# A change to a kernel

A Trainium2 kernel in raw Bass. Each change is traced through the code before it is run; then its result is given, and at the end why.

## The inputs

The reference program's inputs, by name, type and shape:

~~~text
x: float32 [4, 1024, 256]
ctx_768: float32 [4, 77, 192]
L0_xattn_Wq: float32 [256, 512]
L0_xattn_Wk: float32 [192, 512]
L0_xattn_Wv: float32 [192, 512]
L0_xattn_Wo: float32 [512, 256]
L0_xattn_bo: float32 [256]
L0_ffn_gate_w: float32 [256, 8]
L0_ffn_w1: float32 [8, 256, 1024]
L0_ffn_b1: float32 [8, 1024]
L0_ffn_w2: float32 [8, 1024, 256]
L0_ffn_b2: float32 [8, 256]
L1_xattn_Wq: float32 [256, 1024]
L1_xattn_Wk: float32 [192, 1024]
L1_xattn_Wv: float32 [192, 1024]
L1_xattn_Wo: float32 [1024, 256]
L1_xattn_bo: float32 [256]
L1_ffn_Wg: float32 [256, 16]
L1_ffn_bg: float32 [16]
L1_ffn_w1: float32 [16, 256, 256]
L1_ffn_b1: float32 [16, 1]
L1_ffn_w2: float32 [16, 256, 256]
L1_ffn_b2: float32 [16, 1]
L1_ffn_w3: float32 [16, 256, 256]
L1_ffn_b3: float32 [16, 1]
~~~

## The kernel

This version passes the check below. Parts that the changes do not touch are left out, as marked.

~~~python
from contextlib import ExitStack
import concourse.bass as bass
from concourse import mybir
F32 = mybir.dt.float32
F32R = mybir.dt.float32r
U32 = mybir.dt.uint32
ALU = mybir.AluOpType
ACT = mybir.ActivationFunctionType
AX_X = mybir.AxisListType.X
P = 128
B, S, D = 4, 1024, 256
KD = D // P
NT = S // P
NC, DC = 77, 192
CH = DC // 2
DH = 64
GH = 8
GP = GH // 2
GW = GH * NC
HALF = GW // 2
NCH = -(-GW // P)
PW = NCH * P
E0, F0, TOPK0 = 8, 1024, 2
FT = F0 // P
CHK = 512
NCK = S // CHK
# ... lines 27 to 31 left out
LOWEST = -3.0e38
class Program:
    def __init__(self, nc, ctx):
        self.nc, self.ctx = nc, ctx
        self.bank = [ctx.enter_context(nc.psum_tensor(f"bank{i}", [P, 512], F32)) for i in range(8)]
        self.x = self.sb("x_res", [P, B * NT, D])
        self.mean = self.sb("mean", [P, B * NT])
        self.rstd = self.sb("rstd", [P, B * NT])
# ... lines 40 to 43 left out
        self.stage = self.sb("stage", [P, STAGE])
        pairs = [heads // 2 for heads in HEADS]
# ... lines 46 to 52 stand in the diff
        engine.wait_ge(sem, value)
        spare = self.carry[:, self.carries:self.carries + 1]
        if engine is self.nc.vector:
            ins = engine.memset(spare, 0.0)
        else:
            ins = engine.tensor_tensor(spare, self.one[:], self.one[:], ALU.mult)
        self.carries += 1
        return ins
# ... lines 61 to 64 left out
    def sb(self, name, shape, dt=F32):
        return self.ctx.enter_context(self.nc.sbuf_tensor(name, shape, dt))
    def sem(self, name):
        return self.ctx.enter_context(self.nc.semaphore(name))
def attention_phase(pr, name, heads, kT, vT, bo_in, load=None):
    nc = pr.nc
    groups = heads // GH
    pairs = heads // 2
    bodies = B * groups // 2
    UB = 2 * NT
    PREPS = NT * (2 // groups)
# ... lines 76 to 81 stand in the diff
        p, t = divmod(kk, NT)
        return ((it + shift) * 2 + p if groups == 1 else it + shift), p, t
# ... lines 84 to 87 left out
    with ExitStack() as ctx:
        def sb(nm, shape, dt=F32):
            return ctx.enter_context(nc.sbuf_tensor(f"{n}.{nm}", shape, dt))
        def sem(nm):
            return pr.sem(f"{n}_{nm}")
        layer = HEADS.index(heads)
# ... lines 94 to 100 stand in the diff
        v_lo = sb("v_lo", [P, 2, NCH, D], F32R)
        xT_hi = sb("xT_hi", [P, KD, S], F32R)
        xT_lo = sb("xT_lo", [P, KD, S], F32R)
        ER = 4
        ex = sb("ex", [P, ER, PW])
        pT = sb("pT", [P, 2, PW])
        pT_hi = sb("pT_hi", [P, 2, PW], F32R)
        pT_lo = sb("pT_lo", [P, 2, PW], F32R)
# ... lines 109 to 113 left out
        mv = sb("mv", [P, 2, NT, 2])
# ... lines 115 to 130 stand in the diff
        sc_done, max_done, sub_done = sem("scores_done"), sem("max_done"), sem("sub_done")
# ... lines 132 to 138 stand in the diff
        bare_ve = sb("bare_ve", [P, B, NT])
        bare_stats_done, bare_mv_done, bare_ve_done = sem("bare_stats_done"), sem("bare_mv_done"), sem("bare_ve_done")
        if load:
# ... lines 142 to 146 left out
        CPB = 4
# ... lines 148 to 157 left out
        FIRST_USES = [("setup", 0, j) for j in range(SETUP)] + [("prep", k) for k in range(AHEAD)]
        PER_BODY = PREPS + 2 * SETUP
# ... lines 160 to 176 left out
                body(bodies - 1, first=False, last=True)
# ... lines 178 to 187 stand in the diff
        def first_preps():
            return [(at, use) for at, use in enumerate(FIRST_USES) if use[0] == "prep"]
# ... lines 190 to 200 stand in the diff
                    inside = [h for h in range(GP) if h * 2 * NC < (c + 1) * P and (h + 1) * 2 * NC > c * P]
                    for h in inside:
                        mm = pe.matmul(bank[:, bass.ts(c - c0, D)], vdiag[:, h * PW + c * P:h * PW + c * P + P],
                                       wo[:, g * GP + h, :], start=(h == inside[0]), stop=(h == inside[-1]))
            return mm
# ... lines 206 to 221 stand in the diff
                                     v_hi[:, p, c0:c0 + m, :].bitcast(F32).rearrange("p c d -> p (c d)"), ALU.subtract)
        def place_kv(dve, it, q, done):
            b, _, g = pass_of(it, q)
            pr.wait_apart(dve, misc_free, done + 1)
# ... lines 226 to 232 stand in the diff
            if j < 0:
                return range(0, NEXT // 2)
            return range(NEXT // 2 + j * NEXT // 2 // SETUP, NEXT // 2 + (j + 1) * NEXT // 2 // SETUP)
        def take_stats(dve, b, t):
            if load and t == 0:
                dve.wait_ge(batch_in[b], 16)
            dve.bn_stats(bare_stats[:, b, t, :], pr.x[:, b * NT + t, :]).then_inc(bare_stats_done, 1)
        def take_mean(dve, b):
# ... lines 241 to 245 left out
            dve.tensor_scalar(bare_ve[:, b, :], bare_mv[:, b, :, 1], EPS, None, ALU.add).then_inc(bare_ve_done, 1)
        def take_rstd(pool, b):
            pool.wait_ge(bare_ve_done, b + 1 - BARE)
            pool.tensor_tensor(pr.rstd[:, bass.ts(b, NT)], bare_ve[:, b, :], power[:], ALU.pow)
        with nc.Block() as block:
            @block.sync
            def _(sp):
                if load:
                    x_in, ident, ctxT_in, wk_in, wv_in, wqT_in, wo_in = load
                    def halves(w):
# ... lines 256 to 263 stand in the diff
                                           (pr.ident[:], ident, ident_in), batch(1),
                                           (w_next[:, 1], halves(wv_in[1]), next_in[1]), batch(2), batch(3)):
                        sp.dma_start(dst, src).then_inc(done, 16)
                sp.dma_start(bo[:], bo_in.to_broadcast([P, D])).then_inc(bo_read, 16)
                if load:
# ... lines 269 to 271 left out
            def _(pe):
                def project(dst, w, j):
                    for c in range(2):
                        mm = pe.matmul(dst[:, 0:B * NC], w[:, c, bass.ts(j, P)], cT[:, c, :], start=(c == 0), stop=(c == 1))
                    mm.then_inc(proj_done, 1)
                def project_next(j):
                    for m in next_of_setup(j):
                        half, mm = divmod(m, NEXT // 2)
                        if mm == 0:
                            pe.wait_ge(next_in[half], 16)
                        pe.wait_ge(proj_copied, OWN + m - 1)
                        project(pr.bank[2 + m % 2], w_next[:, half], mm)
                if load:
                    pe.wait_ge(proj_in, 48)
                    for j in range(OWN):
                        if j >= 4:
                            pe.wait_ge(proj_copied, j - 3)
                        project(pr.bank[j % 4], wk if j < pairs else wv, j % pairs)
                    project_next(-1)
# ... lines 291 to 297 stand in the diff
                        pe.wait_ge(misc_free, 2)
# ... lines 299 to 301 left out
            def _(act):
                def project_copy(n, m, bank):
                    act.wait_ge(proj_done, m + 1 + (OWN if n else 0))
                    kv, j = divmod(m, HEADS[n] // 2)
                    act.activation((pr.vT if kv else pr.kT)[n][:, j, :], bank[:, 0:B * NC], ACT.Copy).then_inc(proj_copied, 1)
                if load:
# ... lines 308 to 311 left out
                for j in range(SETUP):
                    act.wait_ge(misc_written, j + 1)
                    setup_hi(act, 0, first_bank[j], 0, j).then_inc(misc_hi, 1)
                    for m in next_of_setup(j):
# ... lines 316 to 322 stand in the diff
                dve.sem_inc(pT_copied, 1)
                dve.sem_inc(res_done, 1)
                dve.sem_inc(misc_free, 1)
                if load:
                    for b in range(BARE, LATE):
                        for t in range(NT):
# ... lines 329 to 336 stand in the diff
                ins.then_inc(vdiag_ready, 1)
                for j in range(SETUP):
                    dve.wait_ge(misc_hi, j + 1)
                    setup_lo(dve, 0, first_bank[j], 0, j).then_inc(misc_free, 1)
# ... lines 341 to 347 stand in the diff
                    pool.memset(pr.one[:], 1.0)
# ... lines 349 to 355 left out
        def _(pe):
            def prep(bank, k):
                for kd in range(KD):
                    mm = pe.transpose(bank[:, bass.ts(kd, P)], xn[:, k % 2, bass.ts(kd, P)], pr.ident[:])
                return mm
            def misc(it, at, use, bank=misc_bank):
                if use[0] == "prep":
                    pe.wait_ge(xn_ready, prep_count(it, use[1]) + 1)
                elif use[2] == 0:
                    pe.wait_ge(vdiag_ready, it * 2 + use[1] + 1)
# ... lines 366 to 403 left out
            def body(it, first, last):
                uses = numbered(it, last)
                done = len(FIRST_USES) + it * PER_BODY
                for k in range(STEPS if last else UB):
                    if k < UB:
# ... lines 409 to 413 left out
                        done = done + len(uses[k])
# ... lines 415 to 420 left out
        def _(act):
            def misc(it, at, use, bank=misc_bank):
                act.wait_ge(misc_written, at + 1)
                if use[0] == "prep":
                    t = use[1] % NT
                    ins = act.activation(xT_hi[:, :, bass.ts(t, P)], bank[:, 0:D].rearrange("p (c t) -> p c t", c=KD),
                                         ACT.Copy)
                else:
                    ins = setup_hi(act, it, bank, use[1], use[2])
                ins.then_inc(misc_hi, 1)
            def exp(it, k):
                u = it * UB + k
                act.wait_ge(sub_done, u + 3)
                act.activation(ex[:, k % ER, 0:GW], ex[:, k % ER, 0:GW], ACT.Exp).then_inc(exp_done, 1)
            def probT_copy(it, k):
# ... lines 436 to 438 left out
                for dst in (pT_hi, pT):
                    act.activation(dst[:, k % 2, 0:CPB * P], probT_bank[0][:], ACT.Copy)
                    ins = act.activation(dst[:, k % 2, CPB * P:PW], probT_bank[1][:, 0:PW - CPB * P], ACT.Copy)
                ins.then_inc(pT_copied, 1)
# ... lines 443 to 456 left out
        def _(dve):
            def misc(it, at, use, bank=misc_bank):
                if use[0] == "prep":
                    cols = bass.ts(use[1] % NT, P)
                    dve.wait_ge(misc_hi, at + 1)
                    ins = dve.tensor_tensor(xT_lo[:, :, cols], bank[:, 0:D].rearrange("p (c t) -> p c t", c=KD),
                                            xT_hi[:, :, cols].bitcast(F32), ALU.subtract)
                else:
                    dve.wait_ge(misc_hi, at + 1)
                    ins = setup_lo(dve, it, bank, use[1], use[2])
                ins.then_inc(misc_free, 1)
            def normalise(it, k, at):
                b, _, t = place(it, k)
                dve.wait_ge(misc_written, at)
                dve.tensor_scalar(xn[:, k % 2, :], pr.x[:, b * NT + t, :], pr.mean[:, bass.ds(b * NT + t, 1)],
                                  pr.rstd[:, bass.ds(b * NT + t, 1)], ALU.subtract, ALU.mult).then_inc(xn_ready, 1)
# ... lines 473 to 490 left out
            def exp_sum(it, k):
                u = it * UB + k
                dve.wait_ge(exp_done, u + 1)
                dve.tensor_reduce(sm[:, k % 2, :], ex[:, k % ER, 0:GW].rearrange("p (h j) -> p h j", h=GH),
                                  AX_X, ALU.add).then_inc(sum_done, 1)
# ... lines 496 to 499 left out
            def residual(it, k):
# ... lines 501 to 505 left out
                xt = pr.x[:, b * NT + t, :]
                dve.tensor_tensor(xt, xt, av_bank[:, 0:D], ALU.add).then_inc(res_done, 1)
# ... lines 508 to 510 left out
                b, _, t = place(it, k)
                dve.bn_stats(stats[:, t, :], pr.x[:, b * NT + t, :])
# ... lines 513 to 518 stand in the diff
                dve.tensor_scalar(ve[:, p, :], mv[:, p, :, 1], EPS, None, ALU.add).then_inc(ve_done, 1)
            for at, use in first_preps():
# ... lines 521 to 524 left out
            def body(it, first, last):
                uses = numbered(it, last)
                done = len(FIRST_USES) + it * PER_BODY
                for k in range(STEPS if last else UB):
# ... lines 529 to 555 left out
                    if k < UB:
                        score_sub(it, k)
# ... lines 558 to 563 stand in the diff
                                take_stats(dve, b, k)
                            if k == NT + b - LATE:
# ... lines 566 to 568 left out
        def _(pool):
            def normalise_probs(it, k):
                u = it * UB + k
                pool.wait_ge(rec_done, u + 1)
                e3 = ex[:, k % ER, 0:GW].rearrange("p (h j) -> p h j", h=GH)
                pool.tensor_tensor(e3, e3, rc[:, k % 2, :].unsqueeze(2).to_broadcast([P, GH, NC]),
                                   ALU.mult).then_inc(mul_done, 1)
# ... lines 576 to 580 left out
            def add_bo(it, k):
                b, _, t = place(it, k)
                pr.wait_apart(pool, xn_ready, prep_count(it, k) + 1)
                xt = pr.x[:, b * NT + t, :]
                pool.tensor_tensor(xt, xt, bo[:], ALU.add).then_inc(bo_added, 1)
            def rstd(it, k):
# ... lines 587 to 593 stand in the diff
                for k in range(STEPS if last else UB):
# ... lines 595 to 602 left out
                    if (k >= LAG_FIN or not first) and (groups == 1 or (k - LAG_FIN) % UB >= NT) and (k - LAG_FIN) % NT == NT - 1:
                        rstd(it, k - LAG_FIN)
            bodies_of(pool, body)
def ffn0_phase(pr, gate_in, iota_in, w1_in, b1_in, w2_in, b2_in, next_wqT_in, next_wo_in):
# ... lines 607 to 620 left out
    with ExitStack() as ctx:
        def sb(nm, shape, dt=F32):
            return ctx.enter_context(nc.sbuf_tensor(f"f0.{nm}", shape, dt))
        def sem(nm):
            return pr.sem(f"f0_{nm}")
# ... lines 626 to 637 left out
        ve = sb("ve", [P, NT])
        power = sb("power", [P, NT])
# ... lines 640 to 643 left out
        mr_sum = sb("mean_rstd_sum", [P, B])
# ... lines 645 to 651 stand in the diff
        lg = sb("logits", [P, B, E0])
# ... lines 653 to 659 left out
        pair = sb("pair", [P, B])
        rpair = sb("rpair", [P, B])
        hit = sb("hit", [P, B, TOPK0, E0])
# ... lines 663 to 669 stand in the diff
        exp_done, routed, comb_done = sem("exp_done"), sem("routed"), sem("comb_done")
# ... lines 671 to 679 left out
        stats_done, mv_done, ve_done, rstd_done = sem("stats_done"), sem("mv_done"), sem("ve_done"), sem("rstd_done")
# ... lines 681 to 689 left out
        def half_of(n, b):
            k = b - PARTS[n][0]
            return t_bank[k // 2][:, bass.ts(k % 2, D)]
# ... lines 693 to 718 left out
        def _(sp):
            sp.dma_start(gate[:], gate_in.rearrange("(c p) e -> p c e", p=P)).then_inc(const_in, 16)
            sp.dma_start(b2[:], b2_in).then_inc(const_in, 16)
            sp.dma_start(iota[:], iota_in).then_inc(const_in, 16)
# ... lines 723 to 739 left out
            for dst, src in zip(pr.query_weights(1), (next_wqT_in, next_wo_in)):
                sp.dma_start(dst, src.rearrange("(c p) n -> p c n", p=P)).then_inc(pr.weights_in[1], 16)
            sp.wait_ge(const_in, 48)
# ... lines 743 to 748 left out
        def _(pe):
# ... lines 750 to 783 left out
            def route(n, stage):
                lo, hi = PARTS[n]
                if stage == 0:
                    if n:
                        pe.wait_ge(bias_copied, n)
# ... lines 789 to 798 stand in the diff
                    pe.wait_ge(routed_copy, 3 * n + 1)
                    for b in range(lo, hi):
                        for kd in range(KD):
                            mm = pe.matmul(half_of(n, b)[:, bass.ts(kd, P)], row[:, place(b), bass.ts(kd, P)], ones_row[:],
                                           start=True, stop=True)
# ... lines 804 to 809 stand in the diff
                                           start=(kd == 0), stop=(kd == KD - 1))
                    mm.then_inc(routed_pe, 1)
            def weighted_b2(n, stage):
# ... lines 813 to 820 left out
                if stage == 1:
                    pe.wait_ge(combT_copied, n + 1)
# ... lines 823 to 829 stand in the diff
            pe.wait_ge(routed_copy, 3)
# ... lines 831 to 850 left out
        def _(act):
            def split_hi(b, piece):
# ... lines 853 to 859 left out
                act.activation(w_hi[:, g % JOBS, bass.ts(q, PIECE)], raw[:, bass.ts(q, PIECE)],
                               ACT.Copy).then_inc(raw_hi, 1)
            def prep(b, t):
                act.wait_ge(xT_written, b * NT + t + 1)
                act.activation(xT_hi[:, :, bass.ts(t % NT, P)],
                               t_bank[t % 2][:, 0:D].rearrange("p (c t) -> p c t", c=KD),
                               ACT.Copy).then_inc(xT_hi_done, 1)
# ... lines 867 to 873 left out
            def route(n, stage):
# ... lines 875 to 886 left out
                if stage == 2:
                    act.wait_ge(routed_pe, 3 * n + 3)
                    act.activation(lg[:, lo:hi, :].rearrange("p b e -> p (b e)"), t_bank[0][:, lo * E0:hi * E0],
                                   ACT.Copy).then_inc(routed_copy, 1)
# ... lines 891 to 920 left out
        def _(dve):
# ... lines 922 to 927 left out
            def normalise(b, t):
# ... lines 929 to 931 left out
                dve.tensor_scalar(xn[:, t % 2, :], pr.x[:, b * NT + t, :], pr.mean[:, col], pr.rstd[:, col],
                                  ALU.subtract, ALU.mult).then_inc(xn_ready, 1)
# ... lines 934 to 951 left out
            def residual(b, i):
# ... lines 953 to 955 left out
                for t in range(TPC):
                    tile = c * TPC + t + shift * NT
                    xt = pr.x[:, b * NT + tile, :]
# ... lines 959 to 962 left out
                    dve.scalar_tensor_tensor(out=xt, in0=y_of(i, t), scalar=pr.route_w[:, b + shift, j:j + 1], in1=xt,
                                             op0=ALU.mult, op1=ALU.add).then_inc(y_read, 1)
# ... lines 965 to 968 left out
            def batch_stats(b):
# ... lines 970 to 973 left out
                pr.wait_apart(dve, rstd_done, b + 1)
                dve.tensor_copy(pr.mean[:, bass.ts(b, NT)], mv[:, :, 0])
                dve.tensor_scalar(ve[:], mv[:, :, 1], EPS, None, ALU.add).then_inc(ve_done, 1)
            count = [0]
            def then(ins):
                count[0] += 1
                ins.then_inc(step, 1)
                dve.wait_ge(step, count[0])
            def route(n, stage):
# ... lines 983 to 990 left out
                if stage == 1:
# ... lines 992 to 995 left out
                    for b in range(lo, hi):
                        ins = dve.max(top[:, b, :], probs[:, b, :])
                    then(ins)
                    for b in range(lo, hi):
                        ins = dve.max_index(pr.route_i[:, b, :], top[:, b, :], probs[:, b, :])
                    ins.then_inc(routed, 1)
                    dve.wait_ge(routed, n + 1)
                if stage == 2:
                    dve.tensor_copy(topi[:, part, :], pr.route_i[:, part, :])
                    then(dve.tensor_tensor(pair[:, part], top[:, part, 0], top[:, part, 1], ALU.add))
                    then(dve.reciprocal(rpair[:, part], pair[:, part]))
                    then(dve.tensor_tensor(pr.route_w[:, part, :], top[:, part, 0:TOPK0],
                                           rpair[:, part].unsqueeze(2).to_broadcast([P, hi - lo, TOPK0]), ALU.mult))
                if stage == 3:
                    for b in range(lo, hi):
                        for j in range(TOPK0):
                            ins = dve.tensor_scalar(hit[:, b, j, :], iota[:], topi[:, b, j:j + 1],
                                                    pr.route_w[:, b, j:j + 1], ALU.is_equal, ALU.mult)
                    then(ins)
                    for b in range(lo, hi):
                        dve.tensor_tensor(comb[:, b, :], hit[:, b, 0, :], hit[:, b, 1, :], ALU.add).then_inc(comb_done, 1)
            def combT_copy(n):
                lo, hi = PARTS[n]
# ... lines 1019 to 1035 stand in the diff
            dve.tensor_tensor(mr[:], pr.mean[:], pr.rstd[:], ALU.mult).then_inc(mr_done, 1)
            dve.wait_ge(mr_done, 1)
            dve.tensor_reduce(mr_sum[:], mr[:].rearrange("p (b t) -> p b t", b=B), AX_X, ALU.add).then_inc(const_set, 1)
            normalise(0, 0)
            normalise(0, 1)
            dve.wait_ge(const_in, 48)
# ... lines 1042 to 1076 left out
        def _(pool):
            def add_bias(b, t):
                shift = t // NT
                pr.wait_apart(pool, xn_ready, b * NT + t + 1)
                xt = pr.x[:, b * NT + t, :]
                pool.tensor_tensor(xt, xt, pr.ffn_bias[:, b + shift, :], ALU.add).then_inc(bias_added, 1)
            def rstd(b):
                pr.wait_apart(pool, ve_done, b + 1)
                pool.tensor_tensor(pr.rstd[:, bass.ts(b, NT)], ve[:], power[:], ALU.pow).then_inc(rstd_done, 1)
            pool.memset(power[:], -0.5).then_inc(rstd_done, 1)
            pool.wait_ge(rstd_done, 1)
            for i in range(NT, B * NT):
# ... lines 1089 to 1095 stand in the diff
                    if t >= 4:
                        pool.wait_ge(pool_acc_done, n - 1)
                    pool.tensor_tensor(scaled[:, t % 2, :], xt, r, ALU.mult).then_inc(scaled_done, 1)
                    pool.wait_ge(scaled_done, (b - 1) * (NT - 2) + t - 1)
                    pool.wait_ge(pool_acc_done, n - 1)
                    ins = pool.tensor_tensor(to, to, scaled[:, t % 2, :], ALU.add)
                ins.then_inc(pool_acc_done, 1)
# ... lines 1103 to 1116 left out
def expert_choice_phase(pr, y_out, xn_dram, wg_in, bg_in, first_row_in, w1_in, b1_in, w2_in, b2_in, w3_in, b3_in):
    nc = pr.nc
    Q = B // 2
    WC = 3 * KD * D
    GT = Q * P
    R = 4
    PRE = 2
    with ExitStack() as outer:
# ... lines 1125 to 1135 left out
        with ExitStack() as ctx:
            def sb(nm, shape, dt=F32):
                return ctx.enter_context(nc.sbuf_tensor(f"f1c.{nm}", shape, dt))
            def sem(nm):
                return pr.sem(f"f1c_{nm}")
# ... lines 1141 to 1149 left out
            ex = sb("ex", [P, CHK])
# ... lines 1151 to 1168 left out
            const_in, xn_ready, xn_sent = sem("const_in"), sem("xn_ready"), sem("xn_sent")
# ... lines 1170 to 1177 left out
            def _(sp):
                sp.dma_start(wg[:], wg_in.rearrange("(c p) e -> p c e", p=P)).then_inc(const_in, 16)
                sp.dma_start(bg[:], bg_in).then_inc(const_in, 16)
                sp.dma_start(first_row[:], first_row_in).then_inc(const_in, 16)
# ... lines 1182 to 1198 left out
            def _(pe):
                def logits(c):
                    b, half = divmod(c, NCK)
# ... lines 1202 to 1241 left out
            def _(dve):
                for i in range(B * NT):
                    dve.tensor_scalar(xn[:, i, :], pr.x[:, i, :], pr.mean[:, i:i + 1], pr.rstd[:, i:i + 1],
                                      ALU.subtract, ALU.mult).then_inc(xn_ready, 1)
                count = [0]
                def then(ins):
                    count[0] += 1
                    ins.then_inc(step, 1)
                    dve.wait_ge(step, count[0])
                dve.wait_ge(const_in, 48)
                dve.wait_ge(logits_done, NCHUNK)
                for half in range(2):
                    at = slice(HB * half, HB * half + HB)
                    ins = dve.tensor_scalar(lg[at, :], lg_bank[half][at, :], bg[at, 0:1], None, ALU.add)
                then(ins)
                for r in range(K1 // 8):
                    cols = bass.ts(r, 8)
                    then(dve.max(vals[:, cols], lg[:]))
                    if r == 0:
                        dve.tensor_scalar(nmax[:], vals[:, 0:1], -1.0, None, ALU.mult).then_inc(nmax_done, 1)
                    ins = dve.max_index(idx[:, cols], vals[:, cols], lg[:])
                    if r == 0:
                        dve.wait_ge(exp_done, 1)
                    if r < K1 // 8 - 1:
                        ins = dve.match_replace(lg[:], vals[:, cols], lg[:], LOWEST)
# ... lines 1267 to 1282 left out
                dve.tensor_tensor(e_arg[:, 0, :], best[:], nmax_all[:], ALU.add).then_inc(args_done, 1)
# ... lines 1284 to 1288 left out
                for half, part in enumerate((lower, upper)):
                    ins = dve.tensor_tensor(z_half[:, half, :], part[:, 3, :], e_val[:, 1 + half, :], ALU.mult)
# ... lines 1291 to 1306 left out
        with ExitStack() as ctx:
            def sb(nm, shape, dt=F32):
                return ctx.enter_context(nc.sbuf_tensor(f"f1.{nm}", shape, dt))
            def sem(nm):
                return pr.sem(f"f1_{nm}")
# ... lines 1312 to 1324 left out
            xg_in = [[sem(f"xg_in{s}{q}") for q in range(Q)] for s in range(R)]
# ... lines 1326 to 1329 left out
            added = [sem(f"added{q}") for q in range(Q)]
# ... lines 1331 to 1334 left out
            def w_of(s, n, kd, lo, hi):
                base = (n * KD + kd) * D
# ... lines 1337 to 1342 left out
            def valid(s, first, last):
# ... lines 1344 to 1349 stand in the diff
                        for n, w in enumerate((w1_in, w2_in, w3_in)):
# ... lines 1351 to 1357 left out
            def _(pool):
                def fetch(it, s):
                    pr.wait_apart(pool, cur_set, it * R + s + 1).then_inc(fetched, 1)
                    for q in range(Q):
                        pool.indirect_dma_start(xg[:, s % R, q, :], None, xn_dram,
                                                bass.IndirectOffsetOnAxis(ap=cur_in[:, s % R, q:q + 1], axis=0)
                                                ).then_inc(xg_in[s % R][q], 16)
                def add_out(it, s, first):
                    e = it * R + s
                    pr.wait_apart(pool, y_out_ready, e + 1)
                    for q in range(Q):
# ... lines 1369 to 1372 left out
                        pool.indirect_dma_start(y_out.rearrange("b s d -> (b s) d"),
                                                bass.IndirectOffsetOnAxis(ap=cur_out[:, s % R, q:q + 1], axis=0),
                                                yo[:, s % R, q, :], None, compute_op=ALU.add).then_inc(added[q], 16)
# ... lines 1376 to 1388 left out
            def _(pe):
                def turn(it, s):
                    rnd, slot = divmod(s, R)
                    for q in range(Q):
                        pe.wait_ge(xg_in[slot][q], it * 16 + (rnd + 1) * 16)
# ... lines 1394 to 1441 left out
            def _(act):
                def split_weights(it, s):
                    rnd, half = divmod(s, 2)
                    act.wait_ge(raw_in[half], it * (R // 2 * 48) + rnd * 48 + 48)
                    act.wait_ge(y_done, it * R + s + 1)
                    act.activation(w_hi[:, s % R, :], raw[:, half, :], ACT.Copy).then_inc(w_hi_done, 1)
# ... lines 1448 to 1539 left out
def build(nc, x_in, ident_in, iota_in, ctxT_in, a0, gate_in, f0, a1, f1, xn_dram, y_out, upto=9):
    with ExitStack() as ctx:
        pr = Program(nc, ctx)
        wqT, wk, wv, wo, bo = zip(a0, a1)
        attention_phase(pr, "a0", HEADS[0], pr.kT[0], pr.vT[0], bo[0],
                        load=(x_in, ident_in, ctxT_in, wk, wv, wqT[0], wo[0]))
# ... lines 1546 to 1610 left out
~~~

## The check

Each version is built for the chip and then run in the instruction-level simulator with its race detector on. The run must end, and the outputs must be finite and agree with the reference within bounds. A version can fail by a data race, a semaphore race, a deadlock, NaN or inf, wrong values, a read of memory that it has not written, or a refusal by the build. The simulator fills memory that was never written with NaN and refuses most reads of bytes that still belong to an earlier tile.

## Change 1, to the kernel above

~~~diff
--- before.py
+++ after.py
@@ -46,7 +46,9 @@
         self.kT = [self.sb(f"kT{n}", [P, pairs[n], B * NC]) for n in range(2)]
         self.vT = [self.sb(f"vT{n}", [P, pairs[n], B * NC]) for n in range(2)]
         self.weights_in = [self.sem(f"weights_in{n}") for n in range(2)]
-        self.carry = self.sb("wait_carry", [P, 256])
+        self.acc = self.sb("acc0", [P, 2, D])
+        self.acc_done = self.sem("acc0_done")
+        self.carry = self.sb("wait_carry", [P, 224])
         self.carries = 0
         self.one = self.sb("one", [P, 1])
     def wait_apart(self, engine, sem, value):
@@ -76,6 +78,7 @@
     AHEAD = 2
     LAG_T, LAG_AV, LAG_RES, LAG_ST, LAG_AG, LAG_FIN = 2, 3, 4, 6, 8, 9
     STEPS = UB + LAG_FIN + 1
+    ROUTER_AT = 12
     n = name
     def place(it, k):
         shift, kk = divmod(k, UB)
@@ -94,7 +97,7 @@
         wqT, wo = pr.query_weights(layer)
         bo = sb("bo", [P, D])
         vdiag = sb("vdiag", [P, GP * (PW + 2 * NC)])
-        kb = sb("kb", [P, GP, NC])
+        kdiag = sb("kdiag", [P, GP, 2, NC])
         g_hi = sb("g_hi", [P, 2, KD, GW], F32R)
         g_lo = sb("g_lo", [P, 2, KD, GW], F32R)
         v_hi = sb("v_hi", [P, 2, NCH, D], F32R)
@@ -115,16 +118,15 @@
         ve = sb("ve", [P, 2, NT])
         power = sb("power", [P, NT])
         if load:
-            wk = sb("wk", [CH, 2, heads * DH])
-            wv = sb("wv", [CH, 2, heads * DH])
+            wk, wv = ex[0:CH, 0:2, 0:heads * DH], ex[0:CH, 2:4, 0:heads * DH]
             w_next = sb("w_next", [CH, 2, 2, HEADS[1] * DH])
             cT = sb("ctxT", [CH, 2, B * NC])
             proj_in, next_in = sem("proj_in"), [sem("next_wk_in"), sem("next_wv_in")]
             ident_in = sem("ident_in")
             proj_done, proj_copied = sem("proj_done"), sem("proj_copied")
         bo_read = sem("bo_in")
-        kb_ready = sem("kb_ready")
-        zeroed, power_set = sem("zeroed"), sem("power_set")
+        kdiag_ready = sem("kdiag_ready")
+        kdiag_zeroed, vdiag_zeroed, power_set = sem("kdiag_zeroed"), sem("vdiag_zeroed"), sem("power_set")
         misc_written, misc_hi, misc_free = sem("misc_written"), sem("misc_hi"), sem("misc_free")
         vdiag_ready = sem("vdiag_ready")
         xn_ready, bo_added = sem("xn_ready"), sem("bo_added")
@@ -132,7 +134,7 @@
         exp_done, sum_done, rec_done, mul_done = sem("exp_done"), sem("sum_done"), sem("rec_done"), sem("mul_done")
         tr_done, pT_copied, pT_lo_done = sem("probsT_done"), sem("pT_copied"), sem("pT_lo_done")
         av_done, res_done = sem("av_done"), sem("res_done")
-        ve_done = sem("ve_done")
+        ve_done, rstd_done = sem("ve_done"), sem("rstd_done")
         BARE, LATE = (0, 2) if load else (B - 1, B - 1)
         bare_stats = sb("bare_stats", [P, B, NT, 6])
         bare_mv = sb("bare_mv", [P, B, NT, 2])
@@ -178,10 +180,6 @@
         def vdiag_rows(lo, off):
             v = vdiag[lo:lo + DH, :].rearrange("p (g z) -> p g z", g=GP)
             return v[:, :, off:off + NC]
-        def heads_in(bank):
-            return bank[:, 0:HALF].rearrange("p (h j) -> p h j", h=GP)
-        def heads_of(g, p, kd, odd):
-            return g[:, p, kd, :].rearrange("p (h o j) -> p h o j", o=2, j=NC)[:, :, odd, :]
         def pass_of(it, q):
             b, p, _ = place(it, q * NT)
             return b, p, (0 if groups == 1 else p)
@@ -190,11 +188,11 @@
         def setup(pe, it, bank, q, j):
             b, p, g = pass_of(it, q)
             if j < 2 * KD:
-                odd, kd = divmod(j, KD)
-                lo = DH * odd
-                for pair in range(GP):
-                    mm = pe.matmul(bank[:, bass.ts(pair, NC)], wqT[lo:lo + DH, g * GP + pair, bass.ts(kd, P)],
-                                   kb[lo:lo + DH, pair, :], start=True, stop=True)
+                kd, half = divmod(j, 2)
+                for k in range(GP // 2):
+                    pair = half * GP // 2 + k
+                    mm = pe.matmul(bank[:, bass.ts(k, 2 * NC)], wqT[:, g * GP + pair, bass.ts(kd, P)],
+                                   kdiag[:, pair, :, :].rearrange("p o j -> p (o j)"), start=True, stop=True)
             else:
                 c0, m = V_USES[j - 2 * KD]
                 for c in range(c0, c0 + m):
@@ -206,16 +204,16 @@
         def setup_hi(act, it, bank, q, j):
             _, p, _ = pass_of(it, q)
             if j < 2 * KD:
-                return act.activation(heads_of(g_hi, p, j % KD, j // KD), heads_in(bank), ACT.Copy,
+                return act.activation(g_hi[:, p, j // 2, bass.ts(j % 2, HALF)], bank[:, 0:HALF], ACT.Copy,
                                       scale=float(DH) ** -0.5)
             c0, m = V_USES[j - 2 * KD]
             return act.activation(v_hi[:, p, c0:c0 + m, :].rearrange("p c d -> p (c d)"), bank[:, 0:m * D], ACT.Copy)
         def setup_lo(dve, it, bank, q, j):
             _, p, _ = pass_of(it, q)
             if j < 2 * KD:
-                return dve.scalar_tensor_tensor(out=heads_of(g_lo, p, j % KD, j // KD), in0=heads_in(bank),
+                return dve.scalar_tensor_tensor(out=g_lo[:, p, j // 2, bass.ts(j % 2, HALF)], in0=bank[:, 0:HALF],
                                                 scalar=float(DH) ** -0.5,
-                                                in1=heads_of(g_hi, p, j % KD, j // KD).bitcast(F32),
+                                                in1=g_hi[:, p, j // 2, bass.ts(j % 2, HALF)].bitcast(F32),
                                                 op0=ALU.mult, op1=ALU.subtract)
             c0, m = V_USES[j - 2 * KD]
             return dve.tensor_tensor(v_lo[:, p, c0:c0 + m, :].rearrange("p c d -> p (c d)"), bank[:, 0:m * D],
@@ -226,7 +224,8 @@
             for odd in range(2):
                 lo = DH * odd
                 dve.tensor_copy(vdiag_rows(lo, NC * odd), vT[lo:lo + DH, g * GP:(g + 1) * GP, bass.ts(b, NC)])
-            dve.tensor_copy(kb[:], kT[:, g * GP:(g + 1) * GP, bass.ts(b, NC)]).then_inc(vdiag_ready, 1)
+                ins = dve.tensor_copy(kdiag[lo:lo + DH, :, odd, :], kT[lo:lo + DH, g * GP:(g + 1) * GP, bass.ts(b, NC)])
+            ins.then_inc(vdiag_ready, 1)
         OWN = 2 * pairs
         NEXT = HEADS[1] if load else 0
         def next_of_setup(j):
@@ -256,8 +255,8 @@
                         return w.rearrange("(c p) n -> p c n", p=CH)
                     def batch(b):
                         return pr.x[:, bass.ts(b, NT), :], x_in[b].rearrange("(t p) d -> p t d", p=P), batch_in[b]
-                    for dst, src, done in ((cT[:], halves(ctxT_in), proj_in), (wk[:], halves(wk_in[0]), proj_in),
-                                           (wv[:], halves(wv_in[0]), proj_in), (w_next[:, 0], halves(wk_in[1]), next_in[0]),
+                    for dst, src, done in ((cT[:], halves(ctxT_in), proj_in), (wk, halves(wk_in[0]), proj_in),
+                                           (wv, halves(wv_in[0]), proj_in), (w_next[:, 0], halves(wk_in[1]), next_in[0]),
                                            batch(0),
                                            (wqT, wqT_in.rearrange("(c p) n -> p c n", p=P), pr.weights_in[0]),
                                            (wo, wo_in.rearrange("(c p) n -> p c n", p=P), pr.weights_in[0]),
@@ -291,7 +290,7 @@
                 pe.wait_ge(pr.weights_in[layer], 32)
                 for j in range(SETUP):
                     if j == 0:
-                        pe.wait_ge(kb_ready, 1)
+                        pe.wait_ge(kdiag_ready, 1)
                     if j == 2 * KD:
                         pe.wait_ge(vdiag_ready, 1)
                     if j == SETUP - 1:
@@ -316,7 +315,7 @@
                         project_copy(1, m, pr.bank[2 + m % 2])
             @block.vector
             def _(dve):
-                dve.memset(ex[:, :, GW:PW], 0.0).then_inc(zeroed, 1)
+                dve.memset(ex[:, :, GW:PW], 0.0)
                 dve.sem_inc(sub_done, 2)
                 dve.sem_inc(tr_done, ER)
                 dve.sem_inc(av_done, 2)
@@ -329,8 +328,12 @@
                             take_stats(dve, b, t)
                         take_mean(dve, b)
                     dve.wait_ge(proj_copied, OWN)
-                dve.tensor_copy(kb[:], kT[:, 0:GP, 0:NC]).then_inc(kb_ready, 1)
-                dve.wait_ge(zeroed, 2)
+                dve.wait_ge(kdiag_zeroed, 1)
+                for odd in range(2):
+                    lo = DH * odd
+                    ins = dve.tensor_copy(kdiag[lo:lo + DH, :, odd, :], kT[lo:lo + DH, 0:GP, 0:NC])
+                ins.then_inc(kdiag_ready, 1)
+                dve.wait_ge(vdiag_zeroed, 1)
                 for odd in range(2):
                     lo = DH * odd
                     ins = dve.tensor_copy(vdiag_rows(lo, NC * odd), vT[lo:lo + DH, 0:GP, 0:NC])
@@ -341,7 +344,8 @@
                 place_kv(dve, 0, 1, SETUP)
             @block.gpsimd
             def _(pool):
-                pool.memset(vdiag[:], 0.0).then_inc(zeroed, 1)
+                pool.memset(kdiag[:], 0.0).then_inc(kdiag_zeroed, 1)
+                pool.memset(vdiag[:], 0.0).then_inc(vdiag_zeroed, 1)
                 pool.memset(power[:], -0.5).then_inc(power_set, 1)
                 pool.wait_ge(power_set, 1)
                 if load:
@@ -513,6 +517,16 @@
             def tile_mean(it, k):
                 _, p, t = place(it, k)
                 dve.bn_aggr(mv[:, p, t, :], stats[:, t, :])
+            def router_sum(t):
+                if t == 0:
+                    dve.wait_ge(rstd_done, 1)
+                to, xt, r = pr.acc[:, t % 2, :], pr.x[:, t, :], pr.rstd[:, t:t + 1]
+                if t < 2:
+                    dve.tensor_scalar(to, xt, r, None, ALU.mult).then_inc(pr.acc_done, 1)
+                else:
+                    dve.wait_ge(pr.acc_done, t - 1)
+                    dve.scalar_tensor_tensor(out=to, in0=xt, scalar=r, in1=to, op0=ALU.mult,
+                                             op1=ALU.add).then_inc(pr.acc_done, 1)
             def batch_mean(it, k):
                 b, p, _ = place(it, k)
                 dve.tensor_copy(pr.mean[:, bass.ts(b, NT)], mv[:, p, :, 0])
@@ -558,6 +572,8 @@
                         done = done + len(uses[k])
                         if k % NT == NT - 1 and not last:
                             place_kv(dve, it, k // NT + 2, done)
+                    if load and last and 0 <= k - ROUTER_AT < NT:
+                        router_sum(k - ROUTER_AT)
                     if first:
                         for b in range(LATE, B):
                             if k < NT:
@@ -587,7 +603,7 @@
                 b, p, _ = place(it, k)
                 count = it * (2 // groups) + (k // NT if groups == 1 else k // UB) + 1
                 pr.wait_apart(pool, ve_done, count)
-                pool.tensor_tensor(pr.rstd[:, bass.ts(b, NT)], ve[:, p, :], power[:], ALU.pow)
+                pool.tensor_tensor(pr.rstd[:, bass.ts(b, NT)], ve[:, p, :], power[:], ALU.pow).then_inc(rstd_done, 1)
             for k in range(AHEAD):
                 add_bo(0, k)
             def body(it, first, last):
@@ -645,7 +661,7 @@
         minus = sb("minus_ones", [P, D])
         ones_row = sb("ones_row", [1, P])
         ones = sb("ones", [P, 1])
-        acc = sb("acc", [P, B, 2, D])
+        acc = sb("acc", [P, B - 1, 2, D])
         scaled = sb("scaled", [P, 2, D])
         row = sb("row", [1, B - 1, D])
         meanT = sb("meanT", [P, B - 1, KD, P])
@@ -663,7 +679,7 @@
         comb = sb("comb", [P, B, E0])
         combT = sb("combT", [E0, B - 1, P])
         const_in, const_set, mr_done = sem("const_in"), sem("const_set"), sem("mr_done")
-        acc_done, scaled_done = sem("acc_done"), sem("scaled_done")
+        scaled_done = sem("scaled_done")
         pool_acc_done = sem("pool_acc_done")
         routed_pe, routed_copy = sem("routed_pe"), sem("routed_copy")
         step, exp_ready = sem("step"), sem("exp_ready")
@@ -789,10 +805,11 @@
                     if n:
                         pe.wait_ge(pool_acc_done, (B - 1) * NT)
                     else:
-                        pe.wait_ge(acc_done, NT)
+                        pe.wait_ge(pr.acc_done, NT)
                     for b in range(lo, hi):
                         for half in range(2):
-                            pe.matmul(half_of(n, b)[0:1, :], ones[:], acc[:, b, half, :], start=(half == 0), stop=False)
+                            pe.matmul(half_of(n, b)[0:1, :], ones[:],
+                                      acc[:, b - 1, half, :] if b else pr.acc[:, half, :], start=(half == 0), stop=False)
                         mm = pe.matmul(half_of(n, b)[0:1, :], mr_sum[:, b:b + 1], minus[:], start=False, stop=True)
                     mm.then_inc(routed_pe, 1)
                 if stage == 1:
@@ -804,6 +821,7 @@
                     mm.then_inc(routed_pe, 1)
                 if stage == 2:
                     pe.wait_ge(routed_copy, 3 * n + 2)
+                    pe.wait_ge(const_in, 48)
                     for b in range(lo, hi):
                         for kd in range(KD):
                             mm = pe.matmul(t_bank[0][:, bass.ts(b, E0)], meanT[:, place(b), kd, :], gate[:, kd, :],
@@ -823,7 +841,6 @@
                     for b in range(lo, hi):
                         mm = pe.matmul(half_of(n, b), combT[:, place(b), :], b2[:], start=True, stop=True)
                     mm.then_inc(bias_done, 1)
-            pe.wait_ge(const_in, 48)
             pe.wait_ge(const_set, 4)
             for stage in range(3):
                 route(0, stage)
@@ -1019,17 +1036,6 @@
                 dve.wait_ge(combT_done, n + 1)
                 dve.tensor_copy(combT[:, place(lo):place(hi - 1) + 1, :].rearrange("e b p -> e (b p)"),
                                 t_bank[0][0:E0, lo * P:hi * P]).then_inc(combT_copied, 1)
-            def scaled_sums(b):
-                for t in range(NT):
-                    i = b * NT + t
-                    to, xt, r = acc[:, b, t % 2, :], pr.x[:, i, :], pr.rstd[:, i:i + 1]
-                    if t < 2:
-                        dve.tensor_scalar(to, xt, r, None, ALU.mult).then_inc(acc_done, 1)
-                    else:
-                        dve.wait_ge(acc_done, t - 1)
-                        dve.scalar_tensor_tensor(out=to, in0=xt, scalar=r, in1=to, op0=ALU.mult,
-                                                 op1=ALU.add).then_inc(acc_done, 1)
-            scaled_sums(0)
             dve.memset(ones[:], 1.0).then_inc(const_set, 1)
             dve.memset(minus[:], -1.0).then_inc(const_set, 1)
             dve.memset(ones_row[:], 1.0).then_inc(const_set, 1)
@@ -1089,7 +1095,7 @@
                 b, t = divmod(i, NT)
                 n = i - NT
                 r = pr.rstd[:, i:i + 1].to_broadcast([P, D])
-                to, xt = acc[:, b, t % 2, :], pr.x[:, i, :]
+                to, xt = acc[:, b - 1, t % 2, :], pr.x[:, i, :]
                 if t < 2:
                     ins = pool.tensor_tensor(to, xt, r, ALU.mult)
                 else:
@@ -1344,6 +1350,8 @@
                 return (s >= 0 or not first) and (s < R or not last)
             @block.sync
             def _(sp):
+                for q in range(Q):
+                    sp.wait_ge(xg_in[0][q], 16)
                 def body(it, first, last):
                     for s in range(PRE if first else 0, R):
                         sp.wait_ge(w_lo_done, it * R + s - 1)
~~~

### Trace

1. Hunks in order.
- Program: adds `pr.acc` [P,2,D] and `acc_done`; `carry` goes from 256 to 224 columns.
- Attention: `ROUTER_AT = 12`; `kb` becomes `kdiag` [P,GP,2,NC].
- `wk`, `wv` become views of `ex`.
- `zeroed` splits in two, `kb_ready` becomes `kdiag_ready`, and `rstd_done` is new.
- `heads_in` and `heads_of` go.
- `setup`, `setup_hi`, `setup_lo`: K uses indexed by (kd, half), with `kdiag` as moving operand.
- `place_kv` and the first block fill `kdiag`; the ex pad memset loses its increment; Pool zeroes `kdiag`, then `vdiag`.
- `router_sum` on Vector at steps 12 to 19 of the last body; Pool `rstd` increments `rstd_done`.
- ffn0: `acc` loses batch 0, the PE waits `pr.acc_done`, the `const_in` wait moves into stage 2, and `scaled_sums` goes.
- f1: sync first waits `xg_in[0][q]` for 16.

2. Is `ex` wide enough for the weights? GW = 8*77 = 616, NCH = 5, PW = 640. HEADS is left out, but `LATE = 2` for the load phase leaves batches 0 and 1 ready before body 0, and `place` gives two batches per body only with groups == 1. So heads = 8 and heads*DH = 512. `ex[0:96, 0:2, 0:512]` and `ex[0:96, 2:4, 0:512]` lie inside [P,4,640]. The 0.0 memset touches columns 616 to 639 and the DMAs touch 0 to 511, so they share no byte. `w[:, c, bass.ts(j, P)]` reaches j%4 = 3, columns 384 to 511.

3. Who next writes columns 0 to 615 of `ex`? The score subtraction in the later engine functions does. The own projections all finish earlier: Vector holds at `dve.wait_ge(proj_copied, OWN)` in the first block, and Activation increments that only after `proj_done`. The subtraction follows on Vector. That WAR is closed without leaning on the block's end.

4. The ex pad memset has no increment now. Its PE readers, the probability transposes, follow `mul_done`, which follows `rec_done` from a later Vector instruction. The Trainium skill's PSUM page makes the Vector queue strict FIFO and says engine-attached updates fire on completion. The later Vector increment therefore carries the memset.

5. Zeroing. Pool `memset(kdiag)` increments `kdiag_zeroed`; Vector waits 1, then copies partitions 0:64 to odd = 0 and 64:128 to odd = 1. `vdiag_zeroed` guards the other pair. The Pool memsets precede any Pool wait, so no cycle forms. Each copy has source and destination on the same partitions. Off-diagonal blocks are never written again and stay 0. The memset is unconditional, so the second attention phase gets it too.

6. K matmul by hand. j = 0: kd 0, half 0, pairs 0 and 1, columns 0:154 and 154:308. j = 1: pair = 1*4//2 + k = 2, 3. j = 3: kd 1, half 1. HALF = 308, so the activation reads exactly the written columns, and 308 fp32 fit a bank. lhsT is [128,128] and rhs [128,154]. Column (odd, i) sums only the 64 rows of head 2*pair+odd, the others being zero. The destination `bass.ts(j % 2, 308)` holds heads 4*half to 4*half+3 in the order (pair, odd, i), the same layout `(h o j)` named before. `setup_lo` takes one PSUM and one SBUF input, which the PSUM page allows. Every matmul is a closed group with start and stop, so clearing bits harms none.

7. Can `place_kv` overwrite `kdiag` while the PE reads it? In the first block it waits `misc_free` for SETUP+1, that is the seed 1 plus SETUP evacuations, each after its matmuls through `misc_written` and `misc_hi`. In a body it waits done+1. `vdiag_ready` is incremented on the last `kdiag` copy, after both vdiag copies in the queue; pass 1 waits 0*2+1+1 = 2, matching one first-block and one `place_kv` increment.

8. Router timing. In the load phase bodies = 2. Is batch 0's new rstd ready at step 12 of body 1? Body 0 reaches k-9 = 6 at most. In body 1, k = 0 gives -9, -9 % 8 = 7, and `rstd(1, -9)`; `divmod(-9,16)` = (-1,7), so batch 0, tile 7. Its count is 2 + (-2) + 1 = 1. That is the first `rstd_done` increment, and Vector waits 1. Pool's step 0 needs only `ve_done` 1 and earlier work, nothing from Vector's step 12, so there is no deadlock. The second increment, batch 1 at k = 8, does not disturb a wait for at least 1.

9. Are the x tiles final? Batch 0's last residual is tile 7 at lag 4, step 11 of body 0, on the same engine a whole body before. Body 1 adds bo only to batches 2 and 3, apart from no tile of batch 0. Steps 12 to 19 lie below STEPS = 26 and the call sits outside `if k < UB`. t = 0, 1 write the two halves; t = 2 waits 1, t = 7 waits 6, which is the completion of t-2 = 5. Two SBUF tensors and a pointer scalar start at partition 0, so the two-quadrant hang of the Vector page does not arise.

10. ffn0 consumers. The PE waits `pr.acc_done` 8 and reads `pr.acc` for b = 0, `acc[:, b-1]` otherwise; Pool writes b-1 from b = 1 on, indices 0 to 2 of B-1 = 3. PARTS is left out, but n = 0 waiting only the batch-0 sum fits either way with the old wait. `acc_done` is created in the program's context and only the load phase increments it, 8 times. Stages 0 and 1 use `ones`, `minus`, `mr_sum` and `ones_row`, all under `const_set` 4. `gate` is first read in stage 2, behind `const_in` 48, and b2 comes later on the same queue.

11. f1 wait. `xg_in[0][q]` rises by 16 from `fetch(0, 0)`, which waits `cur_set` 1. Weights of the first PRE = 2 experts are loaded outside this loop, and `body` starts at s = 2. Does `cur_set` depend on the sync queue? Its incrementer and the prologue are left out. Nothing printed makes the indices need weights. A later fetch into slot 0 only raises the value further; the first had reached 16 before the PE consumed it, so the value 16 has one source.

12. Space. f1 grows by 2048-128 = 1920 bytes per partition; the second attention by 1920+1232 = 3152; the first falls by 8192-3152 = 5040; ffn0 is down 128. The totals cannot be formed. Semaphores net about +4, all held for the program; the present count is unseen.

13. Carry columns. `add_bo` traces 32 in the first attention, rstd 4, `place_kv` about 3. The second attention, with a looped body, may take some 35; ffn0 at most about 40; f1 about 24. That is roughly 140, plus hidden calls, under 224. Not provable, but comfortable.

14. Weighing. No printed line gives a fault. The residual risks are a build refusal over space, semaphores or carry columns, then a hang through the f1 wait. The riskiest new access is Vector's read of `pr.rstd` in `router_sum`, closed by `dve.wait_ge(rstd_done, 1)`; the next is `wk` within `ex`, closed by `dve.wait_ge(proj_copied, OWN)`. The forecast is a pass.

Verdict before the run: it passes the check (chance of passing: 81 in 100).

### Result

The version passed the check.

## Why change 1 passed

A near version failed with a semaphore race:

~~~text
SemaphoreRace: DVE (I-7702) waits for semaphore $178 a1_zeroed >= 2, which can be met by Pool (I-7729) (incremented it to 1), Pool (I-7730) (incremented it to 2) and also by Pool (I-7729) (incremented it to 1), DVE (I-7694) (incremented it to 3): on hardware the wait may pass after either.
~~~

From that version to this one (the hunks that bear on the fault; 14 others are left out):

~~~diff
--- before.py
+++ after.py
@@ -124,5 +127,5 @@
         bo_read = sem("bo_in")
         kdiag_ready = sem("kdiag_ready")
-        zeroed, power_set = sem("zeroed"), sem("power_set")
+        kdiag_zeroed, vdiag_zeroed, power_set = sem("kdiag_zeroed"), sem("vdiag_zeroed"), sem("power_set")
         misc_written, misc_hi, misc_free = sem("misc_written"), sem("misc_hi"), sem("misc_free")
         vdiag_ready = sem("vdiag_ready")
@@ -313,5 +316,5 @@
             @block.vector
             def _(dve):
-                dve.memset(ex[:, :, GW:PW], 0.0).then_inc(zeroed, 1)
+                dve.memset(ex[:, :, GW:PW], 0.0)
                 dve.sem_inc(sub_done, 2)
                 dve.sem_inc(tr_done, ER)
@@ -326,10 +329,10 @@
                         take_mean(dve, b)
                     dve.wait_ge(proj_copied, OWN)
-                dve.wait_ge(zeroed, 2)
+                dve.wait_ge(kdiag_zeroed, 1)
                 for odd in range(2):
                     lo = DH * odd
                     ins = dve.tensor_copy(kdiag[lo:lo + DH, :, odd, :], kT[lo:lo + DH, 0:GP, 0:NC])
                 ins.then_inc(kdiag_ready, 1)
-                dve.wait_ge(zeroed, 3)
+                dve.wait_ge(vdiag_zeroed, 1)
                 for odd in range(2):
                     lo = DH * odd
@@ -342,6 +345,6 @@
             @block.gpsimd
             def _(pool):
-                pool.memset(kdiag[:], 0.0).then_inc(zeroed, 1)
-                pool.memset(vdiag[:], 0.0).then_inc(zeroed, 1)
+                pool.memset(kdiag[:], 0.0).then_inc(kdiag_zeroed, 1)
+                pool.memset(vdiag[:], 0.0).then_inc(vdiag_zeroed, 1)
                 pool.memset(power[:], -0.5).then_inc(power_set, 1)
                 pool.wait_ge(power_set, 1)
~~~

The easiest place to break was the zeroing handshake. In the near version three increments met on one semaphore: Vector's `ex` pad memset and Pool's memsets of `kdiag` and `vdiag`. Vector then waited for 2 before copying into `kdiag`, and later for 3.

The message names both ways to reach 2. One is Pool I-7729 and I-7730, which by the increment order are the `kdiag` and `vdiag` memsets. The other is I-7729 with DVE I-7694, the `ex` memset. The deciding rule comes from the message: a wait that different sets of increments can meet is refused. Both sets named contain the `kdiag` memset, so stale data under that wait is not shown by the message.

Here `pool.memset(kdiag[:], 0.0).then_inc(kdiag_zeroed, 1)` is the only increment of its semaphore, and `dve.wait_ge(kdiag_zeroed, 1)` can be met by nothing else. `vdiag_zeroed` is likewise single. The `ex` memset lost its increment. Its ordering now rests on later Vector increments in queue order and on the block's end, likely sufficient; the PE's wait before reading the pad is left out. The kernel before the change also shared `zeroed`, but had two increments and waited for 2, so every increment was needed.

The trace in hindsight. The forecast was right. Step 5 carries it, since `kdiag_zeroed` and `vdiag_zeroed` each guard their own copies, but it never states that each has exactly one increment, which is what the near version's message turns on. Step 4 rightly treats the lost `ex` increment. The recounts agree: 308 columns in step 6, count 1 for `rstd(1, -9)` in step 8, and 1920, 3152 and 5040 bytes in step 12. Steps 4, 11, 12 and 13 rest partly on left-out lines or estimates: the PE wait, the incrementer of `cur_set`, and the space, semaphore and carry totals. The pass settles those doubts for the build and simulator; a chip run is not run.

To carry over. When a wait is placed part-way through several increments of one semaphore from different engines, check that only one set of increments can reach its value; an intermediate value invites a semaphore race where waiting for the full sum did not.
